# Edge-bias addition in the edge products: a three-term bf16 split of `b_e`, its setup and buffers, and the order and flags of the PSUM accumulation

A Trainium2 kernel in Tile, reviewed for correctness before it was run.

## The reference

~~~python
import numpy as np
import jax
import jax.numpy as jnp
def _softmax(x, axis=-1):
    return jax.nn.softmax(x, axis=axis)
def _gelu(x):
    return jax.nn.gelu(x, approximate=True)
def _silu(x):
    return jax.nn.silu(x)
def _sigmoid(x):
    return jax.nn.sigmoid(x)
def _layernorm(x, axis=-1, eps=1e-05):
    m = jnp.mean(x, axis=axis, keepdims=True)
    v = jnp.var(x, axis=axis, keepdims=True)
    return (x - m) / jnp.sqrt(v + eps)
def _scatter_add(tgt, idx, src, axis=0):
    return tgt.at[idx].add(src)
def _segment_sum(src, seg, n):
    return jax.ops.segment_sum(src, seg, n)
kernel_name = 'mk_gnn_resnorm_d1_gnn_r8_62d724'
def setup_inputs(seed: int=0):
    np.random.seed(seed)
    _w = jnp.asarray
    def _rec_inputs():
        import jax
        import jax.numpy as jnp
        _gk = jax.random.key(seed)
        x = -0.0003929 + 0.9999 * jax.random.normal(jax.random.fold_in(_gk, 1), (8192, 256), jnp.float32)
        src = jax.random.randint(jax.random.fold_in(_gk, 2), (131072,), 0, 8192, jnp.int32)
        dst = jax.random.randint(jax.random.fold_in(_gk, 3), (131072,), 0, 8192, jnp.int32)
        _o = jnp.argsort(dst, stable=True)
        src = src[_o]
        dst = dst[_o]
        edge_attr_64 = 8.74812e-05 + 1.00005 * jax.random.normal(jax.random.fold_in(_gk, 12), (131072, 64), jnp.float32)
        return (x, src, dst, edge_attr_64)
    x, src, dst, edge_attr_64 = _rec_inputs()
    def _L0_gnn_setup():
        import math
        import jax, jax.numpy as jnp
        import numpy as np
        N, C, E, ED, B, H = (8192, 256, 131072, 64, 256, 4)
        NPG = N // B
        BN_EPS = 1e-05
        def _bn(h, gamma, beta):
            return h * (gamma / jnp.sqrt(1.0 + BN_EPS)) + beta
        key = jax.random.key(seed)
        ks = jax.random.split(key, 16)
        g = lambda k, shape, fan: (jax.random.normal(k, shape) / np.sqrt(fan)).astype(jnp.float32)
        x = jax.random.normal(ks[0], (N, C), dtype=jnp.float32)
        edge_index = jax.random.randint(ks[1], (2, E), 0, N)
        edge_attr = jax.random.normal(ks[2], (E, ED), dtype=jnp.float32)
        batch = jnp.repeat(jnp.arange(B), NPG)
        return {'x': x, 'edge_attr': edge_attr, 'w_e': g(ks[3], (ED, C), ED), 'b_e': jnp.zeros((C,), jnp.float32), 'w1': g(ks[4], (C, C), C), 'b1': jnp.zeros((C,), jnp.float32), 'w2': g(ks[5], (C, C), C), 'b2': jnp.zeros((C,), jnp.float32), 'bn1_g': jnp.ones((C,), jnp.float32), 'bn1_b': jnp.zeros((C,), jnp.float32), 'in_w': g(ks[6], (3 * C, C), C), 'in_b': jnp.zeros((3 * C,), jnp.float32), 'out_w': g(ks[7], (C, C), C), 'out_b': jnp.zeros((C,), jnp.float32), 'bn2_g': jnp.ones((C,), jnp.float32), 'bn2_b': jnp.zeros((C,), jnp.float32), 'm_w1': g(ks[8], (C, 2 * C), C), 'm_b1': jnp.zeros((2 * C,), jnp.float32), 'm_w2': g(ks[9], (2 * C, C), 2 * C), 'm_b2': jnp.zeros((C,), jnp.float32), 'bn3_g': jnp.ones((C,), jnp.float32), 'bn3_b': jnp.zeros((C,), jnp.float32), 'edge_index': edge_index, 'batch': batch}
    _L0_gnn_all = _L0_gnn_setup()
    _L0_gnn_in = {k: v for k, v in _L0_gnn_all.items() if k in ('w_e', 'b_e', 'w1', 'b1', 'w2', 'b2', 'bn1_g', 'bn1_b', 'in_w', 'in_b', 'out_w', 'out_b', 'bn2_g', 'bn2_b', 'm_w1', 'm_b1', 'm_w2', 'm_b2', 'bn3_g', 'bn3_b')}
    del _L0_gnn_all
    return {'x': x, 'src': src, 'dst': dst, 'edge_attr_64': edge_attr_64, 'L0_gnn_w_e': _L0_gnn_in['w_e'], 'L0_gnn_b_e': _L0_gnn_in['b_e'], 'L0_gnn_w1': _L0_gnn_in['w1'], 'L0_gnn_b1': _L0_gnn_in['b1'], 'L0_gnn_w2': _L0_gnn_in['w2'], 'L0_gnn_b2': _L0_gnn_in['b2'], 'L0_gnn_bn1_g': _L0_gnn_in['bn1_g'], 'L0_gnn_bn1_b': _L0_gnn_in['bn1_b'], 'L0_gnn_in_w': _L0_gnn_in['in_w'], 'L0_gnn_in_b': _L0_gnn_in['in_b'], 'L0_gnn_out_w': _L0_gnn_in['out_w'], 'L0_gnn_out_b': _L0_gnn_in['out_b'], 'L0_gnn_bn2_g': _L0_gnn_in['bn2_g'], 'L0_gnn_bn2_b': _L0_gnn_in['bn2_b'], 'L0_gnn_m_w1': _L0_gnn_in['m_w1'], 'L0_gnn_m_b1': _L0_gnn_in['m_b1'], 'L0_gnn_m_w2': _L0_gnn_in['m_w2'], 'L0_gnn_m_b2': _L0_gnn_in['m_b2'], 'L0_gnn_bn3_g': _L0_gnn_in['bn3_g'], 'L0_gnn_bn3_b': _L0_gnn_in['bn3_b']}
def reference(x, src, dst, edge_attr_64, L0_gnn_w_e, L0_gnn_b_e, L0_gnn_w1, L0_gnn_b1, L0_gnn_w2, L0_gnn_b2, L0_gnn_bn1_g, L0_gnn_bn1_b, L0_gnn_in_w, L0_gnn_in_b, L0_gnn_out_w, L0_gnn_out_b, L0_gnn_bn2_g, L0_gnn_bn2_b, L0_gnn_m_w1, L0_gnn_m_b1, L0_gnn_m_w2, L0_gnn_m_b2, L0_gnn_bn3_g, L0_gnn_bn3_b):
    import jax
    import jax.numpy as jnp
    def _L0_gnn_ref(x, edge_attr, w_e, b_e, w1, b1, w2, b2, bn1_g, bn1_b, in_w, in_b, out_w, out_b, bn2_g, bn2_b, m_w1, m_b1, m_w2, m_b2, bn3_g, bn3_b, edge_index, batch):
        import math
        import jax, jax.numpy as jnp
        import numpy as np
        N, C, E, ED, B, H = (8192, 256, 131072, 64, 256, 4)
        NPG = N // B
        BN_EPS = 1e-05
        def _bn(h, gamma, beta):
            return h * (gamma / jnp.sqrt(1.0 + BN_EPS)) + beta
        src, dst = (edge_index[0], edge_index[1])
        ea = edge_attr @ w_e + b_e
        msg = jax.nn.relu(x[src] + ea)
        agg = jax.ops.segment_sum(msg, dst, num_segments=N)
        t = x + agg
        h_local = jax.nn.relu(t @ w1 + b1) @ w2 + b2
        h_local = _bn(h_local + x, bn1_g, bn1_b)
        hd = x.reshape(B, NPG, C)
        qkv = hd @ in_w.T + in_b
        q, k, v = jnp.split(qkv, 3, axis=-1)
        dh = C // H
        rs = lambda a: a.reshape(B, NPG, H, dh).transpose(0, 2, 1, 3)
        q, k, v = (rs(q), rs(k), rs(v))
        scores = jnp.einsum('bhqd,bhkd->bhqk', q, k) / np.sqrt(dh)
        attn = jax.nn.softmax(scores, axis=-1)
        o = jnp.einsum('bhqk,bhkd->bhqd', attn, v).transpose(0, 2, 1, 3).reshape(B, NPG, C)
        h_attn = (o @ out_w.T + out_b).reshape(N, C)
        h_attn = _bn(h_attn + x, bn2_g, bn2_b)
        out = h_local + h_attn
        out = out + (jax.nn.relu(out @ m_w1 + m_b1) @ m_w2 + m_b2)
        return _bn(out, bn3_g, bn3_b)
    edge_index = jnp.stack([src, dst])
    batch0 = jnp.zeros((8192,), jnp.int32)
    x = _layernorm(x + _L0_gnn_ref(x, edge_attr_64, L0_gnn_w_e, L0_gnn_b_e, L0_gnn_w1, L0_gnn_b1, L0_gnn_w2, L0_gnn_b2, L0_gnn_bn1_g, L0_gnn_bn1_b, L0_gnn_in_w, L0_gnn_in_b, L0_gnn_out_w, L0_gnn_out_b, L0_gnn_bn2_g, L0_gnn_bn2_b, L0_gnn_m_w1, L0_gnn_m_b1, L0_gnn_m_w2, L0_gnn_m_b2, L0_gnn_bn3_g, L0_gnn_bn3_b, edge_index, batch0), axis=-1)
    return x
_drawn_inputs = setup_inputs
def setup_inputs(seed=0):
    import zlib
    import numpy as np
    out = dict(_drawn_inputs(seed))
    spreads = {'L0_gnn_b_e': (0.0, 0.1),
     'L0_gnn_b1': (0.0, 0.724),
     'L0_gnn_b2': (0.0, 0.568),
     'L0_gnn_bn1_g': (1.0, 0.2),
     'L0_gnn_bn1_b': (0.0, 0.624),
     'L0_gnn_in_b': (0.0, 0.464),
     'L0_gnn_out_b': (0.0, 0.577),
     'L0_gnn_bn2_g': (1.0, 0.554),
     'L0_gnn_bn2_b': (0.0, 0.637),
     'L0_gnn_m_b1': (0.0, 0.8),
     'L0_gnn_m_b2': (0.0, 0.697),
     'L0_gnn_bn3_g': (1.0, 0.2),
     'L0_gnn_bn3_b': (0.0, 0.8)}
    factors = {}
    for name, (base, spread) in spreads.items():
        noise = np.random.default_rng([zlib.crc32(name.encode()), seed]).standard_normal(out[name].shape)
        drawn = base * np.exp(spread * noise) if base else spread * noise
        out[name] = jnp.asarray(drawn.astype(out[name].dtype))
    for name, factor in factors.items():
        out[name] = (out[name] * factor).astype(out[name].dtype)
    return out
~~~

## The kernel before

This version passed the check below.

Parts that the change does not touch are left out, as marked.

~~~python
from contextlib import ExitStack
import concourse.bass as bass
import concourse.tile as tile
from concourse import mybir
from concourse.bass import ds
from concourse.masks import make_identity
from concourse._compat import with_exitstack
FP = mybir.dt.float32
I32 = mybir.dt.int32
AF = mybir.ActivationFunctionType
ALU = mybir.AluOpType
AX = mybir.AxisListType
PSUM = bass.MemoryType.PSUM
DRAM = bass.MemoryType.DRAM
PE = mybir.EngineType.PE
P = 128
N, C, E, ED, H, NPG = 8192, 256, 131072, 64, 4, 32
DH = C // H
KC = C // P
BE = 1024
NB = E // BE
NH = 4
WN = P // NH
TJ = BE // NH // P
TB = NH * TJ
QR = 32
EQ = P // QR
NPB = N // NB
WB = 160
WL = 48
CH = 512
NCH = N // CH
BPC = NB // NCH
TN = CH // P
GT = P // NPG
NX = 20
BUFS = 6
RUN = 3
FETCHED = [44, 54, 64, 76, 86, 98]
FROM = 26
ND = 2
NV = 24
TAIL = 104
SPLIT = 122
AGG_ROWS = N + 2 * P
AHEAD = 10.0
LATE = 12.0
TAIL_LATE = 9.9
STARTS = [4.8, 7.5, 13.2, 17.0, 20.5]
TE = 1
RS = 1.0 / (1.0 + 1e-5) ** 0.5
LN_EPS = 1e-5
REST = -1.0
PAUSE = -2.0
AFTER = -3.0
# ... lines 56 to 58 left out
SLACK = [int(slack(b)) for b in range(NB)]
def first_node(b):
    return b * NPB - SLACK[b]
def window(b):
    return NPB + 2 * SLACK[b]
VECS = ["b1", "b2", "bn1_g", "bn1_b", "in_b", "out_b", "bn2_g", "bn2_b", "m_b1", "m_b2", "bn3_g", "bn3_b"]
@with_exitstack
def gnn_kernel(ctx: ExitStack, tc: tile.TileContext, x, src, dst, edge_attr, w, out):
    nc = tc.nc
    const = ctx.enter_context(tc.tile_pool(name="const", bufs=1))
    dram = ctx.enter_context(tc.tile_pool(name="dram", bufs=1, space=DRAM))
    srcd = const.tile([P, ND * NH, TJ], I32, name="srcd")
    for b in range(ND):
        for m in range(EQ):
            (nc.sync, nc.scalar)[m % 2].dma_start(
                srcd[m * QR : (m + 1) * QR, b * NH : (b + 1) * NH, :],
                src[b * BE : (b + 1) * BE].rearrange("(g j r m) -> m r g j", j=TJ, r=QR, m=EQ)[m],
            )
    ident = const.tile([P, P], FP, name="ident")
    make_identity(nc, ident)
    iota_n = const.tile([P, WB], FP, name="iota_n")
    nc.gpsimd.iota(iota_n, pattern=[[1, WB]], base=0, channel_multiplier=0, allow_small_or_imprecise_dtypes=True)
    iota_p = const.tile([P, 1], FP, name="iota_p")
    nc.gpsimd.iota(iota_p, pattern=[[0, 1]], base=0, channel_multiplier=1, allow_small_or_imprecise_dtypes=True)
    eps_t = const.tile([P, 1], FP, name="eps_t")
    nc.vector.memset(eps_t, LN_EPS)
    sel = const.tile([P, P], FP, name="sel")
    nc.vector.memset(sel, 0.0)
    for h in range(2):
        nc.vector.memset(sel[h * ED : h * ED + 1, :], 1.0)
    xb = dram.tile([N, C], FP, name="xb")
    agg = dram.tile([AGG_ROWS, C], FP, name="agg")
    srci = const.tile([P, NB, TB], I32, name="srci")
    rel = const.tile([P, NB, TB], FP, name="rel")
    wrow = const.tile([P, NB], FP, name="wrow")
    width = const.tile([1, 1], I32, name="width")
    we = const.tile([P, C], FP, name="we")
    be = const.tile([P, C], FP, name="be")
    w1 = const.tile([P, KC, C], FP, name="w1")
    w2 = const.tile([P, KC, C], FP, name="w2")
    mw1 = const.tile([P, KC, 2 * C], FP, name="mw1")
    mw2 = const.tile([P, 2 * KC, C], FP, name="mw2")
    inT = const.tile([P, KC, 3 * C], FP, name="inT")
    outT = const.tile([P, KC, C], FP, name="outT")
    nrows = sum(w[v].shape[0] // P for v in VECS)
    vec = const.tile([P, nrows], FP, name="vec")
    col = {}
    r = 0
    for v in VECS:
        n = w[v].shape[0] // P
        col[v] = (r, n)
        r += n
    def v_(name, i=0, n=1):
        return vec[:, col[name][0] + i : col[name][0] + i + n]
    bd = const.tile([P, TN, H, GT, NPG], FP, name="bd")
    s1 = const.tile([P, KC], FP, name="s1")
    s2 = const.tile([P, KC], FP, name="s2")
    s3 = const.tile([P, KC], FP, name="s3")
    s12 = const.tile([P, KC], FP, name="s12")
    cA = const.tile([P, KC], FP, name="cA")
    c3 = const.tile([P, KC], FP, name="c3")
    diag = const.tile([P, KC, P], FP, name="diag")
    c3row = const.tile([P, C], FP, name="c3row")
    fast = ExitStack()
    epool = fast.enter_context(tc.tile_pool(name="edge", bufs=1))
    npool = fast.enter_context(tc.tile_pool(name="node", bufs=1))
    pps = fast.enter_context(tc.tile_pool(name="fast_ps", bufs=1, space=PSUM))
    def bank():
        return pps.tile([P, CH], FP, name="at", tag="at", bufs=4)
    def bank2():
        return pps.tile([P, 2, CH], FP, name="pe", tag="pe", bufs=2)
    xs_of, fetches, marks, mark_at, setup = {}, [], [], [0.0, 0], [True]
    def mark(ps, ins):
        if marks and marks[-1][1] is ps.tensor:
# ... lines 133 to 140 left out
    def begin(t, spread=0.0):
        new = marks[mark_at[1] :]
        for i, m in enumerate(new):
            m[0] += spread * (i + 1) / len(new)
        mark_at[:] = [t, len(marks)]
    def hold_fetches():
        i = 0
        former = None
        for n, fetch in fetches:
            if former:
                tc.add_manual_dep(
                    fetch, former.name,
                    mybir.DependencyInfo(mybir.DependencyClass.NoSync, mybir.DependencyReason.DATA), reason="in order",
                )
            while i < len(marks) and marks[i][0] <= n * 1.254 - AHEAD:
                i += 1
            former = fetch
            if i:
                tc.add_manual_dep(
                    fetch, marks[i - 1][2].name,
                    mybir.DependencyInfo(mybir.DependencyClass.Sync, mybir.DependencyReason.DATA), reason="hold",
                )
    def gather(b):
        xs = epool.tile([P, NH, TJ, C], FP, name="xs", tag="xs", bufs=BUFS)
        for h in range(NH):
            for j in range(TJ):
# ... lines 167 to 169 left out
                fetches.append((
                    b * TB + h * TJ + j,
                    nc.gpsimd.indirect_dma_start(
                        out=xs[:, h, j, :],
                        out_offset=None,
                        in_=x if b < NX else xb[:, :],
                        in_offset=bass.IndirectOffsetOnAxis(ap=idx, axis=0),
                    ).ins,
                ))
        xs_of[b] = xs
    last_src = const.tile([P, P], I32, name="last_src")
    xf_of = {}
    def row_stream():
        for b in FETCHED:
            xf = xf_of[b] = epool.tile([P, C], FP, name="xf", tag="xf", bufs=2)
            for r in range(QR):
                _, rows = nc.values_load_multi_w_load_instructions(
                    last_src[b : b + 1, r * EQ : (r + 1) * EQ], engines=[mybir.EngineType.SP], min_val=0, max_val=N - 1,
                    skip_runtime_bounds_check_because="src holds rows of x, as for the gathers",
                )
                for m, row in enumerate(rows):
                    nc.sync.dma_start(xf[m * QR + r : m * QR + r + 1, :], xb[ds(row, 1), :])
                yield
    rows_to_come = row_stream()
    quota = [0]
    def fetch_rows(b):
        quota[0] += RUN if b >= FROM else 0
    def some_rows():
        if quota[0]:
            quota[0] -= 1
            next(rows_to_come, None)
    ea_of = {}
    def load_edges(b):
        ea = ea_of[b] = epool.tile([P, QR + NH * EQ * ED], FP, name="ea", tag="ea", bufs=4)
        for j in range(TJ):
            for i in range(ED // QR):
                p0, c0 = j * ED + i * QR, (1 - i) * QR
                nc.sync.dma_start(
                    ea[p0 : p0 + QR, c0 : c0 + NH * EQ * ED].rearrange("r (g d) -> r g d", g=NH),
                    edge_attr[b * BE : (b + 1) * BE, :].rearrange("(g j r m) d -> j r g (m d)", j=TJ, r=QR, m=EQ)[j],
                )
    gather(0)
    gather(1)
    eaT_of, spots = {}, []
    def between():
        for do in spots:
            do()
    def edge_transpose(b):
        ea = ea_of.pop(b)
        eaT = eaT_of[b] = epool.tile([P, NH * EQ, QR], FP, name="eaT", tag="eaT", bufs=2)
        nc.vector.transpose(eaT, ea[:, QR:].rearrange("p (g d) -> p g d", d=ED)[:, :, :QR])
    pe_of, msg_of, oh_of, pw_of, newest = {}, {}, {}, {}, {}
    def edge_products(b, pairs=range(0, NH, 2)):
        eaT = eaT_of[b].rearrange("p (h m) r -> p h (m r)", h=NH)
        for h in pairs:
            pe = bank2().rearrange("p i (u c) -> p i u c", u=2)
            half = [slice(i * ED, (i + 1) * ED) for i in range(2)]
            if b < NX:
                for i, rows in enumerate(half):
                    matmul(
                        pe[:, i], sel[rows, :], be[rows, None, :].to_broadcast([ED, 2, C]), start=True, stop=False, skip_group_check=True
                    )
            for u in range(2):
                for i, rows in enumerate(half):
                    matmul(
                        pe[:, i, u, :], eaT[rows, h + u], we[rows, :], start=(b >= NX), stop=True, skip_group_check=True
                    )
            pe_of[b, h] = pe
    loaded = [3]
    def next_edges(b):
        if b < NB:
            edge_transpose(b)
        ahead = 2 + (b >= 24) + (b >= 26)
        while loaded[0] < min(b + ahead, NB - 1):
            loaded[0] += 1
            load_edges(loaded[0])
        fetch_rows(b - 2)
    def edge_messages(b, pairs=range(0, NH, 2), of_pair=range(2)):
        xs = xs_of[b]
        if b not in msg_of:
            msg_of[b] = xs
        msg = msg_of[b]
        n = 2 if b < NB - 1 else 1
        for h in pairs:
            pe = pe_of[b, h]
            for u in of_pair[::n]:
                hs = slice(h + u, h + u + n)
                if h + u + n == NH and b in FETCHED:
                    for us, js, rows in (
                        (slice(0, 2), slice(0, TJ - 1), xs[:, h:]), (slice(0, 1), slice(TJ - 1, TJ), xs[:, h:]),
                        (slice(1, 2), slice(TJ - 1, TJ), xf_of[b]),
                    ):
                        rows = rows[:, None, None, :] if rows is xf_of[b] else rows[:, us, js].rearrange("p u i c -> p i u c")
                        nc.vector.tensor_add(
                            msg[:, h:][:, us, js].rearrange("p u i c -> p i u c"), pe[:, js, us, :], rows
                        )
                    nc.scalar.activation(msg[:, hs], msg[:, hs], AF.Relu)
                    continue
                for js in [slice(0, TJ)] if n == 2 or h + u < NH - 1 else [slice(j, j + 1) for j in range(TJ)]:
                    nc.vector.tensor_add(
                        msg[:, hs, js].rearrange("p u i c -> p i u c"), pe[:, js, u : u + n, :],
                        xs[:, hs, js].rearrange("p u i c -> p i u c"),
                    )
                    nc.scalar.activation(msg[:, hs, js], msg[:, hs, js], AF.Relu)
        between()
    def edge_hot(b):
        oh = oh_of[b] = epool.tile([P, TB, WN], FP, name="oh", tag="oh", bufs=2)
        for t0 in range(0, TB, TB // 2):
            ts = slice(t0, t0 + TB // 2)
            nc.vector.tensor_tensor(
                oh[:, ts],
                iota_n[:, None, :WN].to_broadcast([P, TB // 2, WN]),
                rel[:, b, ts, None].to_broadcast([P, TB // 2, WN]),
                ALU.is_equal,
            )
    def group_sums(pw, i, b, turns):
        for h, j in turns:
            matmul(
                pw[h * WN : (h + 1) * WN, i, :], oh_of[b][:, h * TJ + j, :], msg_of[b][:, h, j, :],
                start=(j == 0), stop=(j == TJ - 1), skip_group_check=True,
            )
    def some_sums(b, turns):
        if b not in pw_of:
            pw_of[b] = pps.tile([P, 2, C], FP, name="pw", tag="at", bufs=4)
        group_sums(pw_of[b], 0, b, turns)
    def pair_sums(i, blocks):
        if not i:
            pw_of[blocks[0]] = pps.tile([P, 2, C], FP, name="pw", tag="at", bufs=4)
        group_sums(pw_of[blocks[0]], i, blocks[i], [(h, j) for j in range(TJ) for h in range(NH)])
    def edge_sums(blocks):
        n = len(blocks)
        pw = pw_of.pop(blocks[0], None)
        if pw is None:
            pw = pps.tile([P, 2, C], FP, name="pw", tag="at", bufs=4)
            for i, b in enumerate(blocks):
                group_sums(pw, i, b, [(h, j) for j in range(TJ) for h in range(NH)])
        ws = epool.tile([P, 2, C], FP, name="ws", tag="ws", bufs=2)
        newest["ws"] = nc.scalar.copy(ws[:, :n], pw[:, :n]).ins
        oh2 = epool.tile([P, 2, WB], FP, name="oh2", tag="oh2")
        for i, b in enumerate(blocks):
            wn = window(b)
            nc.vector.tensor_scalar(oh2[:, i, :wn], iota_n[:, :wn], wrow[:, b : b + 1], None, ALU.is_equal)
        return blocks, ws, oh2
    def edge_place(blocks, ws, oh2):
        l2 = pps.tile([P, KC, C], FP, name="l2", tag="at", bufs=4)
        last = len(blocks) - 1
        n = first_node(blocks[0])
        for i, b in enumerate(blocks):
            at, wn = first_node(b) - n, window(b)
            for k in range(KC):
                matmul(
                    l2[:, k, at : at + wn], ws[:, i, k * P : (k + 1) * P], oh2[:, i, :wn],
                    start=(i == 0 and k == 0), stop=(i == last), skip_group_check=True,
                )
        end = max(first_node(b) + window(b) for b in blocks)
# ... lines 325 to 329 left out
    chunk = [{} for _ in range(NCH)]
    stated = [True]
    def load_nodes(n0, st, pool):
        xn = st["xn"] = pool.tile([P, TN, C], FP, name="xn", tag="xn", bufs=4)
        nc.sync.dma_start(xn, x[ds(n0, CH), :].rearrange("(t p) c -> p t c", p=P))
    with tc.tile_pool(name="setup", bufs=1) as sp:
        srci_r = npool.tile([P, BE], I32, name="srci_r", tag="y")
        nc.sync.dma_start(srci_r, src.rearrange("(s e) -> s e", s=NB))
        load_edges(0)
        dsti_r = npool.tile([P, BE], I32, name="dsti_r", tag="h1")
        for h in range(2):
            nc.sync.dma_start(we[h * ED : (h + 1) * ED, :], w["w_e"])
        load_edges(1)
        nc.sync.dma_start(be, w["b_e"][None, :].to_broadcast([P, C]))
        nc.sync.dma_start(dsti_r, dst.rearrange("(s e) -> s e", s=NB))
        nc.sync.dma_start(last_src, src.rearrange("(s e) -> s e", s=NB)[:, BE - P :])
        in_r = npool.tile([P, 3 * KC, C], FP, name="in_r", tag="m1")
        out_r = npool.tile([P, KC, C], FP, name="out_r", tag="vn")
        vec_r = npool.tile([nrows, P], FP, name="vec_r", tag="pr")
        for v in VECS:
            r, n = col[v]
            nc.sync.dma_start(vec_r[r : r + n, :], w[v].rearrange("(r p) -> r p", p=P))
        nc.sync.dma_start(in_r, w["in_w"].rearrange("(o p) c -> p o c", p=P))
        load_nodes(0, chunk[0], npool)
        nc.sync.dma_start(out_r, w["out_w"].rearrange("(o p) c -> p o c", p=P))
        load_nodes(CH, chunk[1], npool)
        srcf = npool.tile([P, NH * TJ, EQ, QR], FP, name="srcf", tag="zT")
        nc.vector.tensor_copy(srcf, srci_r.rearrange("s (t r m) -> s t m r", r=QR, m=EQ))
        for h in range(NH):
            ps = bank()[:, : TJ * NB].rearrange("p (j s) -> p j s", j=TJ)
            for j in range(TJ):
                nc.tensor.transpose(ps[:, j, :], srcf[:, h * TJ + j].rearrange("s m r -> s (m r)"), ident)
            nc.vector.tensor_copy(srci[:, :, h * TJ : (h + 1) * TJ].rearrange("p s j -> p j s"), ps)
        for b in range(2):
            edge_transpose(b)
            load_edges(b + 2)
        begin(STARTS[0])
        edge_products(0, (0,))
        begin(STARTS[1])
        edge_products(0, (2,))
        next_edges(2)
        edge_messages(0)
        nc.vector.memset(bd, 0.0)
        def turned(rows, cols, no):
            for o in range(0, no, 2):
                ps = bank().rearrange("p (k n) -> p k n", k=KC)
                for i in range(2):
                    for k in range(KC):
                        turn(ps[:, k, i * P : (i + 1) * P], rows[:, o + i, k * P : (k + 1) * P], ident)
                nc.scalar.copy(cols[:, :, o * P : (o + 2) * P], ps)
        begin(STARTS[2])
        turned(in_r, inT, 3 * KC)
        ps = bank()[:, :nrows]
        turn(ps, vec_r, ident[:nrows, :nrows])
        nc.vector.tensor_copy(vec, ps)
        for s, g in ((s1, "bn1_g"), (s2, "bn2_g"), (s3, "bn3_g")):
            nc.vector.tensor_scalar(s, v_(g, 0, KC), RS, None, ALU.mult)
        nc.vector.tensor_add(s12, s1, s2)
        t1 = sp.tile([P, KC], FP, name="t1")
        t2 = sp.tile([P, KC], FP, name="t2")
        nc.vector.tensor_mul(t1, s1, v_("b2", 0, KC))
# ... lines 391 to 394 left out
        t3 = sp.tile([P, KC], FP, name="t3")
# ... lines 396 to 398 left out
        dstf = npool.tile([P, NH * TJ, EQ, QR], FP, name="dstf", tag="oT")
        nc.vector.tensor_copy(dstf, dsti_r.rearrange("s (t r m) -> s t m r", r=QR, m=EQ))
        dst3 = dstf.rearrange("s (h j) m r -> s h (j m r)", j=TJ)
        lo = sp.tile([P, NH], FP, name="lo")
        hi = sp.tile([P, NH], FP, name="hi")
# ... lines 404 to 415 left out
        base = sp.tile([P, 1], FP, name="base")
        top = sp.tile([P, 1], FP, name="top")
        wide_by = sp.tile([P, 1], FP, name="wide_by")
        ups = [b for b in range(1, NB) if SLACK[b] != SLACK[b - 1]]
        assert all(abs(SLACK[b] - SLACK[b - 1]) == 8 for b in ups)
        fell = [b for b in ups if SLACK[b] < SLACK[b - 1]]
        nc.vector.tensor_scalar(wide_by, iota_p, float(ups[0]), None, ALU.is_ge)
        for b in ups[1:]:
            nc.vector.scalar_tensor_tensor(
                wide_by, iota_p, float(b), wide_by, op0=ALU.is_lt if b in fell else ALU.is_ge, op1=ALU.add
            )
        nc.vector.tensor_scalar(wide_by, wide_by, 8.0, float(SLACK[0] - 8 * len(fell)), ALU.mult, ALU.add)
        nc.vector.tensor_scalar(base, iota_p, float(NPB), wide_by, ALU.mult, ALU.subtract)
        nc.vector.tensor_scalar(top, iota_p, float(NPB), wide_by, ALU.mult, ALU.add)
        over = sp.tile([P, 3, NH], FP, name="over")
        nc.vector.tensor_sub(over[:, 0, :], hi, lo)
        nc.vector.tensor_scalar(over[:, 0, :], over[:, 0, :], float(WN - 1), None, ALU.subtract)
        nc.vector.tensor_scalar(lo, lo, base, None, ALU.subtract)
        nc.vector.tensor_scalar(over[:, 1, :], lo, -1.0, None, ALU.mult)
        nc.vector.tensor_scalar(over[:, 2, :], hi, top, float(NPB - 1), ALU.subtract, ALU.subtract)
        worst = sp.tile([P, 1], FP, name="worst")
        nc.vector.tensor_reduce(worst, over.rearrange("p a h -> p (a h)"), AX.X, ALU.max)
        lo2 = npool.tile([P, NH, WN], FP, name="lo2", tag="qk")
        nc.vector.tensor_copy(lo2, lo[:, :, None].to_broadcast([P, NH, WN]))
        iota_w = sp.tile([P, 1], FP, name="iota_w")
        nc.vector.tensor_copy(iota_w, iota_p)
        for h in range(1, NH):
            step = sp.tile([P, 1], FP, name="step", tag="step", bufs=2)
            nc.vector.tensor_scalar(step, iota_p, float(h * WN), float(-WN), ALU.is_ge, ALU.mult)
            nc.vector.tensor_add(iota_w, iota_w, step)
        ps = bank()[:, : 2 * NB].rearrange("p (i s) -> p i s", i=2)
        turn(ps[:, 0, :], lo2.rearrange("p h n -> p (h n)"), ident)
        turn(ps[:, 1, :], worst.to_broadcast([P, P]), ident)
        begin(STARTS[4])
        nc.vector.tensor_scalar(wrow, ps[:, 0, :], iota_w, None, ALU.add)
        widthf = sp.tile([1, 1], FP, name="widthf")
        nc.vector.tensor_reduce(widthf, ps[0:1, 1, :], AX.X, ALU.max)
        nc.vector.tensor_scalar(widthf, widthf, 0.0, None, ALU.max)
        nc.vector.tensor_copy(width, widthf)
    def attention_front(n0, st, pool, bank):
# ... lines 456 to 459 left out
        xT = st["xT"] = pool.tile([P, KC, CH], FP, name="xT", tag="xT", bufs=4)
        hA = st["hA"] = pool.tile([P, KC, CH], FP, name="hA", tag="hA", bufs=4)
# ... lines 462 to 470 left out
        qk = st["qk"] = pool.tile([P, 2 * KC, CH], FP, name="qk", tag="qk")
# ... lines 472 to 480 left out
    def attention_back(st, pool, bank, bank2):
        xT, hA, qk = st["xT"], st["hA"], st["qk"]
        vn = pool.tile([P, TN, C], FP, name="vn", tag="vn")
        for t0 in range(0, TN, 2):
            ps = bank()
            for t in range(t0, t0 + 2):
                for k in range(KC):
# ... lines 488 to 493 left out
                    )
            nc.vector.tensor_copy(vn[:, t0 : t0 + 2, :].rearrange("p t c -> p (t c)"), ps)
            st["v"] = t0 + 2 == TN
            yield 1.7
        pr = pool.tile([P, TN, H, NPG], FP, name="pr", tag="pr")
        for hh in range(H // 2):
            two = bank2()
            for t in range(TN):
                for s in range(2):
                    a = t * P
                    matmul(
                        two[:, s, a : a + P],
                        qk[s * DH : (s + 1) * DH, hh, a : a + P],
                        qk[s * DH : (s + 1) * DH, KC + hh, a : a + P],
                        start=True,
                        stop=True,
                    )
            two4 = two.rearrange("p s (t k) -> p s t k", t=TN)
            for g in range(GT):
                q = slice(g * NPG, (g + 1) * NPG)
                nc.scalar.copy(pr[q, :, 2 * hh : 2 * hh + 2, :].rearrange("p t s k -> p s t k"), two4[q, :, :, q])
        st["scores"] = True
        yield 1.8
        prf = pr.rearrange("p t h k -> p (t h k)")
        pr3 = pr.rearrange("p t h k -> p (t h) k")
        mx = pool.tile([P, TN * H], FP, name="mx", tag="mx")
        nc.vector.tensor_reduce(mx, pr3, AX.X, ALU.max)
        parts = [slice(a, a + H) for a in range(0, TN * H, H)]
        for q in parts:
            nc.vector.tensor_sub(pr3[:, q], pr3[:, q], mx[:, q, None].to_broadcast([P, H, NPG]))
        nc.scalar.activation(prf, prf, AF.Exp, scale=1.0 / DH**0.5)
        yield PAUSE if stated[0] else 0.0
        sm = pool.tile([P, TN * H], FP, name="sm", tag="sm")
        nc.vector.tensor_reduce(sm, pr3, AX.X, ALU.add)
        nc.vector.reciprocal(sm, sm)
        for q in parts:
            nc.vector.tensor_mul(pr3[:, q], pr3[:, q], sm[:, q, None].to_broadcast([P, H, NPG]))
        for g in range(GT):
            q = slice(g * NPG, (g + 1) * NPG)
            nc.vector.transpose(bd[q, :, :, g, :].rearrange("p t h q -> p (t h) q"), pr3[q])
        yield AFTER if stated[0] else REST
        oT = pool.tile([P, KC, CH], FP, name="oT", tag="oT")
        for k in range(KC):
            ps = bank()
            for t in range(TN):
                for s in range(2):
                    h = 2 * k + s
                    matmul(
                        ps[s * DH : (s + 1) * DH, t * P : (t + 1) * P],
                        vn[:, t, h * DH : (h + 1) * DH],
                        bd[:, t, h].rearrange("p g q -> p (g q)"),
                        start=True,
                        stop=True,
                    )
            nc.scalar.activation(oT[:, k, :], ps, AF.Identity, bias=v_("in_b", 2 * KC + k))
        yield 1.8
        for o in range(KC):
            ps = bank()
            for k in range(KC):
                matmul(
                    ps, outT[:, k, o * P : (o + 1) * P], oT[:, k, :], start=(k == 0), stop=(k == KC - 1)
                )
            nc.vector.scalar_tensor_tensor(
                hA[:, o, :], ps, s2[:, o : o + 1], hA[:, o, :], op0=ALU.mult, op1=ALU.add
            )
            st["done"] = o == KC - 1
            yield 1.7
    def dense(n0, st, pool, bank, a=0, z=CH, own=("h1", "m1", "zT", "y", "")):
        assert st["done"]
        w, cs = z - a, slice(a, z)
        tiles = [(t // P, min(P, w - t)) for t in range(0, w, P)]
        whole, nt, part = w // P, len(tiles), w / CH
        groups = ([(P, slice(0, whole))] if whole else []) + ([(w % P, slice(whole, nt))] if w % P else [])
        xr = st["xn"][:, a // P : a // P + nt, :]
# ... lines 568 to 575 left out
        h1 = pool.tile([P, KC, w], FP, name="h1", tag=own[0])
        for o in range(KC):
            newest["relu"] = nc.scalar.activation(h1[:, o, :], layer(w1, KC, o, tT), AF.Relu, bias=v_("b1", o)).ins
            yield 1.7 * part
        for o in range(KC):
            newest["dense"] = nc.vector.scalar_tensor_tensor(
                hA[:, o, :], layer(w2, KC, o, h1), s1[:, o : o + 1], hA[:, o, :], op0=ALU.mult, op1=ALU.add
            ).ins
            yield 1.7 * part
        m1 = pool.tile([P, 2 * KC, w], FP, name="m1", tag=own[1])
        for o in range(2 * KC):
            newest["relu"] = nc.scalar.activation(m1[:, o, :], layer(mw1, KC, o, hA), AF.Relu, bias=v_("m_b1", o)).ins
            yield 1.7 * part
        zT = pool.tile([P, KC, w], FP, name="zT", tag=own[2])
        for o in range(KC):
# ... lines 591 to 593 left out
        y = pool.tile([P, nt, C], FP, name="y", tag=own[3])
        st6 = pool.tile([P, TN, 6], FP, name="st", tag="st" + own[4])
        mv = pool.tile([P, TN, 2], FP, name="mv", tag="mv" + own[4])
        for o in range(KC):
            newest["dense"] = nc.vector.tensor_add(zT[:, o, :], layer(mw2, 2 * KC, o, m1), zT[:, o, :]).ins
            yield 3.4 * part
        for t2 in range(0, nt, 2):
            n2 = min(2, nt - t2)
# ... lines 602 to 614 left out
        rstd = pool.tile([P, TN], FP, name="rstd", tag="rstd" + own[4])
        for wt, ts in groups:
            nc.scalar.activation(rstd[:wt, ts], mv[:wt, ts, 1], AF.Sqrt, bias=eps_t[:wt])
        st["dense"] = z == CH
        yield 0.9 * part
        for wt, ts in groups:
            nc.vector.reciprocal(rstd[:wt, ts], rstd[:wt, ts])
        for t, wt in tiles:
            nc.vector.tensor_scalar(
                y[:wt, t, :], y[:wt, t, :], mv[:wt, t, 0:1], rstd[:wt, t : t + 1], ALU.subtract, ALU.mult
            )
        for wt, ts in groups:
# ... lines 627 to 631 left out
    def dense_rows(n0, st, pool, bank, a, own=("h1", "m1", "zT", "y", ""), ahead=False):
# ... lines 633 to 635 left out
        y = pool.tile([P, C], FP, name="y", tag=own[3])
        st6 = pool.tile([P, 6], FP, name="st", tag="st" + own[4])
        mv = pool.tile([P, 2], FP, name="mv", tag="mv" + own[4])
        rstd = pool.tile([P, 1], FP, name="rstd", tag="rstd" + own[4])
        xc = pool.tile([P, C], FP, name="xc", tag=own[2])
        nc.vector.tensor_add(xc, st["xn"][:, a // P, :], c3row)
        def sum_of_x():
            ps = bank()[:, :C]
            nc.tensor.matmul(ps, ident, xc, start=True, stop=False, skip_group_check=True)
            return ps
        def layer(wt, nk, outs, act):
            ps = [bank()[:, :P] for _ in outs]
            for k in range(nk):
                for i, o in enumerate(outs):
                    nc.tensor.matmul(
                        ps[i], wt[:, k, o * P : (o + 1) * P], act[:, k, :], start=(k == 0), stop=(k == nk - 1)
# ... lines 652 to 656 left out
        h1 = pool.tile([P, KC, P], FP, name="h1", tag=own[0])
# ... lines 658 to 661 left out
        for o, ps in layer(w2, KC, range(KC), h1):
            newest["dense"] = nc.vector.scalar_tensor_tensor(
                hA[:, o, :], ps, s1[:, o : o + 1], hA[:, o, :], op0=ALU.mult, op1=ALU.add
            ).ins
        yield 0.9
        m1 = pool.tile([P, 2 * KC, P], FP, name="m1", tag=own[1])
# ... lines 668 to 674 left out
        for k in range(KC):
            nc.tensor.matmul(
                out_ps[:, k * P : (k + 1) * P], hA[:, k, :], diag[:, k, :], start=False, stop=False,
                skip_group_check=True,
            )
        yield 0.45
        for k in range(2 * KC):
            nc.tensor.matmul(
                out_ps, m1[:, k, :], mw2[:, k, :], start=False, stop=(k == 2 * KC - 1), skip_group_check=True
            )
            if k == KC - 1:
# ... lines 686 to 690 left out
        nc.vector.reciprocal(rstd, rstd)
        nc.vector.tensor_scalar(y, out_ps, mv[:, 0:1], rstd, ALU.subtract, ALU.mult)
        nc.sync.dma_start(out[ds(n0 + a, P), :], y)
        yield 0.0
    xp_of = {}
    steps = [[("m1", 0, 2), ("y", 2, 1)], [("h1", 3, 1), ("zT", 4, 1)], [("m1", 5, 2), ("y", 7, 1)],
             [("h1", 8, 1), ("zT", 9, 1)], [("m1", 10, 2), ("y", 12, 1)], [("h1", 13, 1), ("zT", 14, 1)],
             [("y", 15, 1)]]
    def rows(ap, c, n):
        return ap[c * CH : (c + n) * CH, :].rearrange("(p t) c -> p t c", p=P)
    def copy_load(i):
        for tag, c, n in steps[i] if i < len(steps) else []:
            xp = xp_of[c] = npool.tile([P, n * TN, C], FP, name="xp", tag=tag)
            nc.sync.dma_start(xp, rows(x, c, n))
    def copy_stream(i):
        for _, c, n in steps[i] if 0 <= i < len(steps) else []:
            xp = xp_of[c]
            for r in range(n * TN):
                nc.vector.tensor_add(xp[:, r, :], xp[:, r, :], be)
                if r == n * TN - 1:
                    nc.sync.dma_start(rows(xb, c, n), xp)
                    xp_of.pop(c)
                yield
# ... lines 714 to 717 left out
    class Work:
        def __init__(self, n):
            self.streams = [[] for _ in range(n)]
            self.rest, self.turn, self.owed = [0] * n, 0, 0.0
            self.at, self.placed_at = [0.0] * n, 0.0
            self.after, self.told = [0] * n, 0
        def add(self, stream, ready, gen):
            self.streams[stream].append((ready, gen))
        def may(self, i):
            s = self.streams[i]
            return s and not self.rest[i] and self.told >= self.after[i] and s[0][0]()
        def run(self, us):
            self.owed += us
            n = len(self.streams)
            self.rest = [max(r - 1, 0) for r in self.rest]
            while self.owed > 0:
                turns = [i % n for i in range(self.turn, self.turn + n)]
# ... lines 735 to 740 left out
                elif t in (REST, PAUSE):
                    self.rest[i] = 2 if t == REST else 1
                elif t == AFTER:
                    self.after[i] = self.told + 1
# ... lines 745 to 771 left out
    PER = 4.9
    PER_X = 4.2
    OTHER = ("vn", "qk", "oT", "pr", "o")
    placed = -1
    with tc.manual_schedule(engines={PE}):
# ... lines 777 to 781 left out
        for c in range(NCH):
            st, before, same = chunk[c], chunk[c - 1], chunk[c - 4]
            front = attention_front(c * CH, st, npool, bank)
            if c < 2:
                next(front)
            work.add(
                FRONT,
                lambda c=c, b=before, s=same: (c < 1 or b.get("scores"))
                and (c < 4 or s.get("dense")),
                front,
            )
            work.add(BACK, lambda s=st: s.get("front"), attention_back(st, npool, bank, bank2))
            if c < NCH - 2:
                work.add(DENSE, summed(c), dense(c * CH, st, npool, bank))
        setup[0] = False
        def banks_of_last():
            one = bank2()
# ... lines 799 to 812 left out
        ):
            own = [OTHER] if i == DENSE2 else []
            if c < NCH - 1:
                d = dense(c * CH, chunk[c], npool, bank, a, z, *own)
            elif z < CH:
                d = dense_rows(c * CH, chunk[c], npool, bank, a, *own)
# ... lines 819 to 987 left out
    with tc.If(wide > 0):
        with tc.tile_pool(name="gen", bufs=1) as pool, tc.tile_pool(name="gen_ps", bufs=1, space=PSUM) as ps_pool:
            iota_g = pool.tile([P, P], FP, name="iota_g")
            nc.vector.tensor_copy(iota_g, iota_n[:, :P])
            before = pool.tile([P, P], FP, name="before")
            nc.vector.tensor_scalar(before, iota_g, iota_p, None, ALU.is_lt)
            spare = pool.tile([P, 1], FP, name="spare")
            nc.vector.tensor_scalar(spare, iota_p, float(AGG_ROWS - P), None, ALU.add)
            zeros = pool.tile([P, C], FP, name="zeros")
# ... lines 997 to 1000 left out
            with tc.For_i(0, E, P * TE) as e0:
                ea = pool.tile([P, TE, ED], FP, name="gea")
                nc.sync.dma_start(ea, edge_attr[ds(e0, P * TE), :].rearrange("(p j) d -> p j d", j=TE))
                si = pool.tile([P, TE], I32, name="gsi")
                nc.sync.dma_start(si, src[ds(e0, P * TE)].rearrange("(p j) -> p j", j=TE))
                di = pool.tile([P, TE], I32, name="gdi")
                nc.sync.dma_start(di, dst[ds(e0, P * TE)].rearrange("(p j) -> p j", j=TE))
                df = pool.tile([P, TE], FP, name="gdf")
                nc.vector.tensor_copy(df, di)
                xs = pool.tile([P, TE, C], FP, name="gxs")
# ... lines 1011 to 1017 left out
                for j in range(TE):
                    tp = ps_pool.tile([ED, P], FP, name="gtp", bufs=1)
                    nc.tensor.transpose(tp, ea[:, j, :], ident)
                    et = pool.tile([ED, P], FP, name="get", bufs=2)
                    nc.scalar.copy(et, tp)
                    pe = ps_pool.tile([P, C], FP, name="gpe", bufs=2)
                    nc.tensor.matmul(pe, et, we[:ED, :], start=True, stop=True)
                    msg = pool.tile([P, C], FP, name="gmsg", bufs=2)
# ... lines 1026 to 1028 left out
                    pt = ps_pool.tile([P, P], FP, name="gpt", bufs=1)
                    nc.tensor.transpose(pt, d.to_broadcast([P, P]), ident)
                    same = pool.tile([P, P], FP, name="gsame", bufs=2)
                    nc.vector.tensor_scalar(same, pt, d, None, ALU.is_equal)
                    pw = ps_pool.tile([P, C], FP, name="gpw", bufs=2)
                    nc.tensor.matmul(pw, same, msg, start=True, stop=True)
                    ws = pool.tile([P, C], FP, name="gws", bufs=2)
                    nc.vector.tensor_copy(ws, pw)
                    dup = pool.tile([P, 4], FP, name="gdup", bufs=2)
                    scr = pool.tile([P, P], FP, name="gscr", bufs=2)
# ... lines 1039 to 1044 left out
                    wi = pool.tile([P, 1], I32, name="gwi", bufs=2)
# ... lines 1046 to 1053 left out
        with tc.tile_pool(name="gfin", bufs=1) as pool, tc.tile_pool(name="gfin_ps", bufs=1, space=PSUM) as ps_pool:
            def gbank():
                return ps_pool.tile([P, CH], FP, name="gat", tag="gat", bufs=4)
            def gbank2():
                return ps_pool.tile([P, 2, CH], FP, name="gat2", tag="gat2", bufs=2)
            with tc.For_i(0, N, CH) as n0:
# ... lines 1060 to 1064 left out
                tn = pool.tile([P, TN, C], FP, name="tn")
# ... lines 1066 to 1073 left out
_WEIGHTS = ["w_e", "b_e", "w1", "b1", "w2", "b2", "bn1_g", "bn1_b", "in_w", "in_b", "out_w", "out_b",
            "bn2_g", "bn2_b", "m_w1", "m_b1", "m_w2", "m_b2", "bn3_g", "bn3_b"]
_INS = ["x", "src", "dst", "edge_attr_64"] + [f"L0_gnn_{n}" for n in _WEIGHTS]
def kernel(**inputs):
# ... lines 1078 to 1082 left out
    for name in _INS:
        a = _np.ascontiguousarray(inputs[name])
        arrays[f"in_{name}_dram"] = a
        args[name] = nc.dram_tensor(
            f"in_{name}_dram", a.shape, mybir.dt.from_np(a.dtype), kind="ExternalInput"
        ).ap()
    out = nc.dram_tensor("out_0_dram", (N, C), FP, kind="ExternalOutput").ap()
# ... lines 1090 to 1097 left out
~~~

## The change

For the first `NX` blocks the edge bias is added on TensorE by a selector matmul, which ran in fp32. The new version splits `b_e` into three bf16 terms held in rows 0, 1 and 2 of each 64-row half, so one cheaper bf16 matmul against a 0/1 selector sums them in PSUM at close to fp32 precision. The edge-feature products now go first and the bias closes each group, so block 0's products need not wait for the split. The split lives in a slot of the `xf` tag, and its scratch borrows the `oT` and `vn` slots.

~~~diff
--- before.py
+++ after.py
@@ -6,8 +6,9 @@
 from concourse.masks import make_identity
 from concourse._compat import with_exitstack
 FP = mybir.dt.float32
 I32 = mybir.dt.int32
+BF = mybir.dt.bfloat16
 AF = mybir.ActivationFunctionType
 ALU = mybir.AluOpType
 AX = mybir.AxisListType
 PSUM = bass.MemoryType.PSUM
@@ -81,12 +82,8 @@
     iota_p = const.tile([P, 1], FP, name="iota_p")
     nc.gpsimd.iota(iota_p, pattern=[[0, 1]], base=0, channel_multiplier=1, allow_small_or_imprecise_dtypes=True)
     eps_t = const.tile([P, 1], FP, name="eps_t")
     nc.vector.memset(eps_t, LN_EPS)
-    sel = const.tile([P, P], FP, name="sel")
-    nc.vector.memset(sel, 0.0)
-    for h in range(2):
-        nc.vector.memset(sel[h * ED : h * ED + 1, :], 1.0)
     xb = dram.tile([N, C], FP, name="xb")
     agg = dram.tile([AGG_ROWS, C], FP, name="agg")
     srci = const.tile([P, NB, TB], I32, name="srci")
     rel = const.tile([P, NB, TB], FP, name="rel")
@@ -209,8 +206,26 @@
                     edge_attr[b * BE : (b + 1) * BE, :].rearrange("(g j r m) d -> j r g (m d)", j=TJ, r=QR, m=EQ)[j],
                 )
     gather(0)
     gather(1)
+    split = epool.tile([P, P + C], BF, name="split", tag="xf", bufs=2)
+    sel3, be3 = split[:, :P], split[:, P:]
+    def split_bias(pool):
+        row = pool.tile([P, 1], FP, name="row")
+        nc.vector.tensor_scalar(row, iota_p, float(ED), float(-ED), ALU.is_ge, ALU.mult)
+        nc.vector.tensor_add(row, row, iota_p)
+        first = pool.tile([P, 1], FP, name="first")
+        nc.vector.tensor_scalar(first, row, 3.0, None, ALU.is_lt)
+        nc.vector.tensor_copy(sel3, first.to_broadcast([P, P]))
+        rest = npool.tile([P, C], FP, name="rest", tag="oT")
+        part = npool.tile([P, C], BF, name="part", tag="vn")
+        less = pool.tile([P, 2], FP, name="less")
+        for i in range(2):
+            nc.vector.tensor_scalar(less[:, i : i + 1], row, float(i + 1), -1.0, ALU.is_ge, ALU.mult)
+        nc.vector.tensor_copy(part, be)
+        nc.vector.scalar_tensor_tensor(rest, part, less[:, 0:1], be, op0=ALU.mult, op1=ALU.add)
+        nc.vector.tensor_copy(part, rest)
+        nc.vector.scalar_tensor_tensor(be3, part, less[:, 1:2], rest, op0=ALU.mult, op1=ALU.add)
     eaT_of, spots = {}, []
     def between():
         for do in spots:
             do()
@@ -223,17 +238,17 @@
         eaT = eaT_of[b].rearrange("p (h m) r -> p h (m r)", h=NH)
         for h in pairs:
             pe = bank2().rearrange("p i (u c) -> p i u c", u=2)
             half = [slice(i * ED, (i + 1) * ED) for i in range(2)]
+            for u in range(2):
+                for i, rows in enumerate(half):
+                    matmul(
+                        pe[:, i, u, :], eaT[rows, h + u], we[rows, :], start=True, stop=(b >= NX), skip_group_check=True
+                    )
             if b < NX:
                 for i, rows in enumerate(half):
                     matmul(
-                        pe[:, i], sel[rows, :], be[rows, None, :].to_broadcast([ED, 2, C]), start=True, stop=False, skip_group_check=True
-                    )
-            for u in range(2):
-                for i, rows in enumerate(half):
-                    matmul(
-                        pe[:, i, u, :], eaT[rows, h + u], we[rows, :], start=(b >= NX), stop=True, skip_group_check=True
+                        pe[:, i], sel3[rows, :], be3[rows, None, :].to_broadcast([ED, 2, C]), start=False, stop=True, skip_group_check=True
                     )
             pe_of[b, h] = pe
     loaded = [3]
     def next_edges(b):
@@ -362,8 +377,9 @@
             nc.vector.tensor_copy(srci[:, :, h * TJ : (h + 1) * TJ].rearrange("p s j -> p j s"), ps)
         for b in range(2):
             edge_transpose(b)
             load_edges(b + 2)
+        split_bias(sp)
         begin(STARTS[0])
         edge_products(0, (0,))
         begin(STARTS[1])
         edge_products(0, (2,))
~~~

## The check

The check is the build for the chip, then a run in the instruction-level simulator with its race detector on. The run must end, and the outputs must be finite and agree with the reference within bounds. The ways it can end:

A. it passes
B. a data race: two accesses to the same memory (SBUF, PSUM or DRAM) that nothing orders, a PSUM bank conflict among them
C. a semaphore race: a wait that different increments can meet, or an increment or clear that is not ordered with a wait and can change what the wait sees
D. deadlock or hang: instructions wait on each other for ever, whether the build finds the cycle, the simulator stops, or the run times out
E. NaN or inf turns up in an output or on the way
F. wrong values: finite, but they differ from the reference by more than the check allows
G. a read of memory that was never written or still holds another tile's data, or an access out of bounds
H. the build refuses the kernel: no space, an operand or instruction that the hardware rules do not allow, or a check of the builder such as low-precision accumulation
I. the chip stops the program with an error

## The review, before the run

**PSUM groups in `edge_products` (highest risk).** `bank2()` gives `[P, 2, CH]` fp32, which is two banks. `pe[:, i, u, :]` is 256 columns, so u=0 and u=1 share bank i. Each output has M = `EQ*QR` = 128, so every write touches all four quadrants.

The old order was one `start=True` bias matmul over all 512 columns of bank i, then two `start=False` products. Both products found their written-bits set and added.

The new order for b < 20, per bank, is:
1. u=0 product with `start=True`: clears the bank's bits, writes columns 0–255 and sets their bits.
2. u=1 product with `start=True`: clears the whole bank's bits again, writes columns 256–511 and sets only those bits.
3. Bias over 512 columns with `start=False, stop=True`: columns 256–511 add, but columns 0–255 have clear bits and are overwritten.

The Trainium skill's PSUM page says that a starting matmul clears bits, not data, over the whole 2 KiB bank on the quadrants it writes. It also says that a matmul without the flag overwrites where the bit is clear. The old kernel already relies on this: `edge_place` uses `start=(i == 0 and k == 0)`, so its k=1 half needs the k=0 start to have cleared the whole bank. That version passed, so the simulator must follow the rule. `skip_group_check=True` silences any complaint of the group check.

In blocks 0–19 the u=0 strips (h = 0 and 2, both j) therefore hold only `b_e`, and their messages become relu(x[src] + b_e). That is 512 of 1024 edges per block, for about 1280 of 8192 nodes. `edge_attr @ w_e` has a standard deviation near 1 and a node has about 16 edges, so `agg` moves by order 1 on those nodes. Layernorm does not hide that. The values stay finite.

For b ≥ `NX` there is no third matmul. The second start clears bits but leaves the u=0 data in place, so those blocks are right.

**Split arithmetic.** `row` is p mod 64 and `first` selects rows 0–2. Row 0 of `be3` is bf16(b). Row 1 is bf16(b − hi). Row 2 is the residue after hi and mid. Later rows are finite and multiplied by zero. Every partition of `be`, `sel3` and `be3` is written. Safe.

**Operand rules.** Both bias operands are bf16, the output is fp32 PSUM, and N = 512 fits one bank. The halves start at partitions 0 and 64 and write different banks, as before. The mixed-dtype vector operations have SBUF inputs with the same start partition. Safe.

**`xf` slots.** `split` is 768 bytes against 1024 for `xf`, with two buffers. The second `xf` (block 54) needs `split` released, whose last read is block 19's products. Row fetching starts only from `FROM` = 26. Safe.

**`oT` and `vn` slots (second doubt).** Both tags have one buffer. `out_r` is written to `vn` before `split_bias`, so `part` waits until the transposes of `out_r` finish. `dstf` follows `rest` in `oT`. The transposes of `out_r` lie in omitted lines. If their `at` bank came after banks that need `dstf`, a slot cycle would close: `dstf` → `rest` → `part` → `out_r` → `at` → `dstf`. If they come before, block 0's bias is only late. In the shown setup, `edge_products(0, …)` uses tag `pe`, not `at`, so it adds no cycle.

**Synchronisation.** Every new tile is tracked by the framework and there are no manual semaphores. `edge_messages` reads `pe` after the bias matmul through the same tile dependency. The two writes of `part` are ordered against its reader. Safe.

**Removed `sel`.** No shown use remains, and `be` is still used by `copy_stream`. Safe.

Least trust: the two `start=True` products sharing a bank ahead of the `start=False` bias.

A 0.06, B 0.02, C 0.01, D 0.14, E 0.01, F 0.72, G 0.02, H 0.02, I 0.00

Forecast: F

## The result

The version gave wrong values.

~~~text
output 0 (8192, 256): relative error 7.736e-02 (under 2e-2 is asked for); farthest at (963, 26): -1.9562714099884033 for -0.058529287576675415
~~~

## The repair

A later version passed the same check. Against the failing version:

~~~diff
--- before.py
+++ after.py
@@ -35,18 +35,19 @@
 TN = CH // P
 GT = P // NPG
 NX = 20
 BUFS = 6
 RUN = 3
 FETCHED = [44, 54, 64, 76, 86, 98]
 FROM = 26
 ND = 2
 NV = 24
+EARLY = 12
 TAIL = 104
 SPLIT = 122
 AGG_ROWS = N + 2 * P
 AHEAD = 10.0
 LATE = 12.0
 TAIL_LATE = 9.9
 STARTS = [4.8, 7.5, 13.2, 17.0, 20.5]
 TE = 1
 RS = 1.0 / (1.0 + 1e-5) ** 0.5
@@ -80,19 +81,19 @@
     iota_n = const.tile([P, WB], FP, name="iota_n")
     nc.gpsimd.iota(iota_n, pattern=[[1, WB]], base=0, channel_multiplier=0, allow_small_or_imprecise_dtypes=True)
     iota_p = const.tile([P, 1], FP, name="iota_p")
     nc.gpsimd.iota(iota_p, pattern=[[0, 1]], base=0, channel_multiplier=1, allow_small_or_imprecise_dtypes=True)
     eps_t = const.tile([P, 1], FP, name="eps_t")
     nc.vector.memset(eps_t, LN_EPS)
     xb = dram.tile([N, C], FP, name="xb")
     agg = dram.tile([AGG_ROWS, C], FP, name="agg")
     srci = const.tile([P, NB, TB], I32, name="srci")
-    rel = const.tile([P, NB, TB], FP, name="rel")
+    rel = const.tile([P, NB, TB], BF, name="rel")
     wrow = const.tile([P, NB], FP, name="wrow")
     width = const.tile([1, 1], I32, name="width")
     we = const.tile([P, C], FP, name="we")
     be = const.tile([P, C], FP, name="be")
     w1 = const.tile([P, KC, C], FP, name="w1")
     w2 = const.tile([P, KC, C], FP, name="w2")
     mw1 = const.tile([P, KC, 2 * C], FP, name="mw1")
     mw2 = const.tile([P, 2 * KC, C], FP, name="mw2")
     inT = const.tile([P, KC, 3 * C], FP, name="inT")
@@ -225,42 +226,44 @@
         nc.vector.scalar_tensor_tensor(rest, part, less[:, 0:1], be, op0=ALU.mult, op1=ALU.add)
         nc.vector.tensor_copy(part, rest)
         nc.vector.scalar_tensor_tensor(be3, part, less[:, 1:2], rest, op0=ALU.mult, op1=ALU.add)
     eaT_of, spots = {}, []
     def between():
         for do in spots:
             do()
     def edge_transpose(b):
         ea = ea_of.pop(b)
-        eaT = eaT_of[b] = epool.tile([P, NH * EQ, QR], FP, name="eaT", tag="eaT", bufs=2)
+        eaT = eaT_of[b] = epool.tile([P, NH * EQ, QR], FP, name="eaT", tag="eaT", bufs=3)
         nc.vector.transpose(eaT, ea[:, QR:].rearrange("p (g d) -> p g d", d=ED)[:, :, :QR])
     pe_of, msg_of, oh_of, pw_of, newest = {}, {}, {}, {}, {}
     def edge_products(b, pairs=range(0, NH, 2)):
         eaT = eaT_of[b].rearrange("p (h m) r -> p h (m r)", h=NH)
         for h in pairs:
             pe = bank2().rearrange("p i (u c) -> p i u c", u=2)
             half = [slice(i * ED, (i + 1) * ED) for i in range(2)]
             for u in range(2):
                 for i, rows in enumerate(half):
                     matmul(
-                        pe[:, i, u, :], eaT[rows, h + u], we[rows, :], start=True, stop=(b >= NX), skip_group_check=True
+                        pe[:, i, u, :], eaT[rows, h + u], we[rows, :], start=(b >= NX or u == 0), stop=(b >= NX), skip_group_check=True
                     )
             if b < NX:
                 for i, rows in enumerate(half):
                     matmul(
                         pe[:, i], sel3[rows, :], be3[rows, None, :].to_broadcast([ED, 2, C]), start=False, stop=True, skip_group_check=True
                     )
             pe_of[b, h] = pe
     loaded = [3]
     def next_edges(b):
-        if b < NB:
+        if b < EARLY:
             edge_transpose(b)
-        ahead = 2 + (b >= 24) + (b >= 26)
+        if EARLY - 1 <= b < NB - 1:
+            edge_transpose(b + 1)
+        ahead = 2 + (b >= EARLY) + (b >= 24) + (b >= 26)
         while loaded[0] < min(b + ahead, NB - 1):
             loaded[0] += 1
             load_edges(loaded[0])
         fetch_rows(b - 2)
     def edge_messages(b, pairs=range(0, NH, 2), of_pair=range(2)):
         xs = xs_of[b]
         if b not in msg_of:
             msg_of[b] = xs
         msg = msg_of[b]
~~~

## Which parts matter

Each of these was run through the same check:

- only the part of the repair at lines 44 to 44 (from `TAIL = 104`) of the failing version: gave wrong values, as before
- only the part of the repair at lines 89 to 89 (from `rel = const.tile([P, NB, TB], FP, name="rel")`) of the failing version: gave wrong values, as before
- only the part of the repair at lines 234 to 234 (from `eaT = eaT_of[b] = epool.tile([P, NH * EQ, QR], FP, name="eaT", tag="ea`) of the failing version: was refused by the build ("ValueError: Not enough space for pool "node" with 86.4375 kb per partition, max_allocated=0 in MemoryType.SB. There was 85.5 kb per partition left /   Pool allocated at kernel.py:121 /   line 1107, in kernel: gnn_kernel(")
- only the part of the repair at lines 245 to 245 (from `pe[:, i, u, :], eaT[rows, h + u], we[rows, :], start=True, stop=(b >= `) of the failing version: passed the check

## Why

The fault is in `edge_products`: both product matmuls of a bank carry `start=True`, and the bias matmul that closes the group carries `start=False`.

`bank2()` gives two banks of 512 fp32 columns, so `pe[:, i, 0, :]` and `pe[:, i, 1, :]` are the two 256-column halves of bank i. For b < `NX` the order within each bank is:

1. The u=0 product, `start=True`: clears the bank's written-bits, writes columns 0–255 and sets their bits.
2. The u=1 product, `start=True`: clears the whole bank's bits again, columns 0–255 included, then writes columns 256–511 and sets only those.
3. The bias, `sel3` against `be3`, `start=False`, over all 512 columns: it adds in 256–511, where the bits are set, and overwrites 0–255, where they are clear.

The data of step 1 survives step 2. Step 3 destroys it.

`edge_messages` then reads `b_e` alone for h = 0 and h = 2, both j. Half of the 1024 edges in each of blocks 0–19 lose `edge_attr @ w_e`. Everything stays finite, so the check fails on values.

Blocks 0–19 hold the first 20/128 of the sorted edges, which is about the first 1280 destination nodes. The farthest output reported, `(963, 26)`, lies in that range. The reported `7.736e-02` was not derived from the code; the exact size of the error is not settled here.

Blocks from `NX` on are correct. They have no third matmul, and a cleared bit does not change data that is read afterwards.

The version before put the bias first, with `start=True` over all 512 columns, and both products with `start=False`. Moving the bias to the end gave the bias the flag that its new place needs, but gave each product a start of its own.

**The repair.** One line removes the fault: `start=(b >= NX or u == 0)`. For b < `NX` the u=0 product clears the bank and writes its half. The u=1 product finds its bits clear, overwrites and sets them. The bias then finds all 512 bits set and adds. This part alone passed the check. It is a cure, since each half now holds product plus bias.

**The other parts:**
- `EARLY = 12` alone gave wrong values as before; on its own nothing reads it.
- `rel` in bf16 alone gave wrong values as before. It frees 2 KiB per partition (128 × 8 elements at 2 bytes less each).
- `eaT` with `bufs=3` alone was refused for space. One more `eaT` buffer is 16 × 32 × 4 = 2 KiB per partition, and the message puts the shortfall at 86.4375 − 85.5 = 0.9375 kb. By this count the bf16 `rel` pays for the third buffer; the pair without the other parts was not run.
- The new schedule in `next_edges` was not run alone. It moves edge transposes and loads earlier and does not touch the flags. The flag line passed without it, so it is not needed for the cure.

The rest of the change, namely the split, its borrowed slots and the bf16 selector, is unchanged in the passing run and so is not at fault.

## On a chip

It would do harm on a chip: the Trainium skill's PSUM page reports, as measured on trn2, that a second start in the same bank and quadrants clears the first group's bits, so the first group's next matmul without a start replaces its partial sum and no error is raised. A trn2 run of this version would therefore be expected to return the same kind of silently wrong messages in blocks 0–19; no chip run is shown.

## The review in hindsight

The review named the cause and the right letter. The deciding step was listing the three matmuls of one bank in issue order and tracking which columns had their bits set after each: "clears the whole bank's bits again, writes columns 256–511 and sets only those bits". It then checked against `edge_place` in the passing version that the simulator follows the whole-bank rule, instead of assuming so.

It also bounded the damage correctly: u=0 strips only, blocks below `NX` only, about 1280 nodes. The worst element, node 963, falls inside that.

The second doubt, a slot cycle through `oT` and `vn`, did not occur: the build finished and the run ended, and the repaired version keeps those slots. The review could not close it from the lines shown and ranked it second. The remark that layernorm does not hide the error was an estimate without a worked number. The letter F rested on it, since the error had to exceed the bound of the check, and the result bears it out.

## What to carry to other kernels

When the matmuls that share a PSUM bank are reordered, write down for each one which columns, on which 32-partition quadrants, have their written-bits set before and after it, over the whole bank and not only over its own output. With several outputs side by side in the columns of a bank, on the same quadrants, and a later matmul adding across all of them, a start on any but the first of them clears the bits of those before it. The next matmul without a start then replaces the earlier output instead of adding to it; in the blocks from `NX` on here no such matmul follows. Starts in different quadrants of one bank, as for the four `h` in `group_sums`, do not clear each other's bits. `skip_group_check=True` was set on these matmuls and the version built and ran, so only the comparison with the reference exposed the loss.
